# A change to a kernel

A Trainium2 kernel in raw Bass. Each change is traced through the code before it is run; then its result is given, and at the end why.

## The inputs

The reference program's inputs, by name, type and shape:

~~~text
x: float32 [512, 768]
src: int32 [8704]
dst: int32 [8704]
edge_type_3: int32 [8704]
edge_type_4: int32 [8704]
L0_gnn_W1: float32 [768, 6144]
L0_gnn_a_src1: float32 [8, 768]
L0_gnn_a_dst1: float32 [8, 768]
L0_gnn_b1: float32 [6144]
L0_gnn_W2: float32 [6144, 768]
L0_gnn_a_src2: float32 [1, 768]
L0_gnn_a_dst2: float32 [1, 768]
L0_gnn_b2: float32 [768]
L1_gnn_W1: float32 [3, 768, 768]
L1_gnn_q1: float32 [768, 4]
L1_gnn_k1: float32 [768, 4]
L1_gnn_b1: float32 [768]
L1_gnn_W2: float32 [3, 768, 768]
L1_gnn_q2: float32 [768, 1]
L1_gnn_k2: float32 [768, 1]
L1_gnn_b2: float32 [768]
L2_gnn_W1: float32 [4, 768, 768]
L2_gnn_root1: float32 [768, 768]
L2_gnn_b1: float32 [768]
L2_gnn_W2: float32 [4, 768, 768]
L2_gnn_root2: float32 [768, 768]
L2_gnn_b2: float32 [768]
L2_gnn_W3: float32 [4, 768, 768]
L2_gnn_root3: float32 [768, 768]
L2_gnn_b3: float32 [768]
L3_gnn_W1: float32 [768, 768]
L3_gnn_b1: float32 [768]
L3_gnn_W2: float32 [768, 768]
L3_gnn_b2: float32 [768]
~~~

## The kernel

This version passes the check below. Parts that the changes do not touch are left out, as marked.

~~~python
from contextlib import ExitStack
import concourse.bass as bass
import numpy as np
from concourse import mybir
F32 = mybir.dt.float32
F32R = mybir.dt.float32r
BF16 = mybir.dt.bfloat16
F16 = mybir.dt.float16
I16 = mybir.dt.int16
I32 = mybir.dt.int32
ALU = mybir.AluOpType
ACT = mybir.ActivationFunctionType
P = 128
N = 512
# ... lines 15 to 23 left out
CH = E // P
NEG = -1.0e30
EPS_SOFTMAX = 1e-16
EPS_NORM = 1e-5
SLOPE = 0.2
ROUND = 1.5 * 2.0 ** 23
HIDDEN_ROWS = (2, 3, 5)
SLOT3 = 4
TOTAL = 7
BIG = 4096.0
def early_loads(nc, ctx):
    early = ctx.enter_context(nc.sbuf_tensor("early", [P, NB * D + 8 * HW], F32))
    raw_in = [ctx.enter_context(nc.semaphore(f"raw_in{p}")) for p in range(3)]
    res_in = ctx.enter_context(nc.semaphore("res_in"))
    stored = ctx.enter_context(nc.semaphore("stored"))
    last_stored = ctx.enter_context(nc.semaphore("last_stored"))
    counted = ctx.enter_context(nc.semaphore("counted"))
    total_stored = ctx.enter_context(nc.semaphore("total_stored"))
    wkq = ctx.enter_context(nc.sbuf_tensor("wkq", [P, KB, 2, 3 * 8], F32R))
    kq_cols = ctx.enter_context(nc.sbuf_tensor("kq_cols", [P, KB, 8], F32))
    hidden_bias = ctx.enter_context(nc.sbuf_tensor("hidden_bias", [P, 3, KB], F32))
    ident = ctx.enter_context(nc.sbuf_tensor("ident", [P, P], F32))
    return {"early": (early, raw_in, res_in), "stores": (stored, last_stored), "counted": counted, "total_stored": total_stored, "ident": ident, "wkq": wkq, "kq_cols": kq_cols, "hidden_bias": hidden_bias}
def split_early(early):
    acc = early[:, 0:NB * D].rearrange("p (m f) -> p m f", m=NB)
    w_raw = early[:, NB * D:NB * D + 6 * HW].rearrange("p (t a f) -> p t a f", t=3, a=2)
    hv = early[:, NB * D + 6 * HW:NB * D + 8 * HW].rearrange("p (a f) -> p a f", a=2)
    return acc, w_raw, hv
WT_PIECES = 2 * 3
WT_GROUPS = 3 * WT_PIECES // 2
EARLY_TILES = 4
HEAD_R = 1
LAST_R = 2
BUCKETS = 8
CHUNKS = CH + BUCKETS - 1
# ... lines 59 to 65 stand in the diff
    return i // 6, i % 6 // 2, i % 2
def grid(step):
    return step * ROUND
def count_edges(nc, shared, x, weights, edges, counts, masks, flag):
    shared["edges"] = edges
def count_and_weigh(nc, shared, x, weights, attn1, bias_rows, counts, masks, flag):
    edges, wkq, hidden_bias = shared["edges"], shared["wkq"], shared["hidden_bias"]
    with ExitStack() as ctx:
        def sb(name, shape, dt):
            return ctx.enter_context(nc.sbuf_tensor(name, shape, dt))
        def sem(name):
            return ctx.enter_context(nc.semaphore(name))
        early, raw_in, res_in = shared["early"]
        ident_f = shared["ident"]
        kq_cols = shared["kq_cols"]
        wt_raw = early[:, 0:WT_PIECES * 2 * HW].rearrange("p (i c) -> p i c", i=WT_PIECES)
        wt_cols = early[:, WT_PIECES * 2 * HW:WT_PIECES * 2 * HW + 2 * N].rearrange("p (g c) -> p g c", g=2)
        key_first = sb("key_first", [P, CHUNKS, P], F16)
        with nc.sbuf_tensor("chunk_hot", [P, CH, CW], F16) as chunk_hot:
            pass
# ... lines 86 to 91 stand in the diff
        kind_part = sb("kind_part", [P, CH], F32)
        in_bucket = sb("in_bucket", [P, BUCKETS, CH], F16)
        place_parts = sb("place_parts", [P, BUCKETS, CH], F32)
        place = sb("place", [P, CH], F32)
        chunk_up = sb("chunk_up", [P, CH], F32)
        chunk_of = sb("chunk_of", [P, CH, 2], F16)
        slot_of = sb("slot_of", [P, CH, 2], F16)
        dst_field = sb("dst_field", [P, CH, 2], F16)
        src_field = sb("src_field", [P, CH, 2], F16)
        bucket_i = sb("bucket_i", [P, BUCKETS], I32)
# ... lines 102 to 108 stand in the diff
            pass
        has_first = sb("has_first", [P, BUCKETS, N], BF16)
        has_second = sb("has_second", [P, BUCKETS, N], BF16)
        total = sb("total", [P, NB, N], I16)
        part_count = sb("part_count", [P, NB, N], I16)
        with nc.sbuf_tensor("fields_hot", [P, CH, 2, CW], F16) as fields_hot:
            pass
        tally = [sb(f"tally{i}", [P, BUCKETS, N], I16) for i in range(3)]
        ident_b = sb("ident_b", [P, P], BF16)
        most = sb("most", [P, 1], F32)
        neg_i = sb("neg_i", [P, N], I32)
        neg_node = sb("neg_node", [P, N], F16)
        pos_i = sb("pos_i", [P, 192], I32)
        pos = sb("pos", [P, 192], F16)
        ones_h = sb("ones_h", [P, P], F16)
# ... lines 124 to 133 stand in the diff
        dst_up = sb("dst_up", [P, CW], F32)
        neg_dst = sb("neg_dst", [P, CW], F32)
        kind3 = sb("kind3", [P, CW], F32)
        kind4 = sb("kind4", [P, CW], F32)
        dst_hot = sb("dst_hot", [P, CHUNKS, N], F16)
        ps = ctx.enter_context(nc.psum_tensor("count_ps", [P, 8, N], F32))
        prefix = ps[:, 0:2, 0:BUCKETS // 2 * CH].rearrange("p a (k c) -> p a k c", k=BUCKETS // 2)
        sums = ps[0:CH, 2, 0:2 * BUCKETS].rearrange("p (k w) -> p k w", w=2)
        totals = ps[:, 2, 64:64 + BUCKETS]
        sorted_fields = ps[:, 3, 0:2 * CW].rearrange("p (a c) -> p a c", a=2)
        edges_in = sem("edges_in")
        setup = sem("setup")
        iota_done = sem("iota_done")
        const_done = sem("const_done")
        sums_ready = sem("sums_ready")
        ident_done = sem("ident_done")
        bucket_ready = sem("bucket_ready")
        sums_done = sem("sums_done")
        sums_copied = sem("sums_copied")
        prefix_done = sem("prefix_done")
        route_ready = sem("route_ready")
        routed = sem("routed")
        decoded = sem("decoded")
        banks_ready = sem("banks_ready")
        first_keys = sem("first_keys")
        second_keys = sem("second_keys")
        third_keys = sem("third_keys")
        dst_ready = sem("dst_ready")
        counted = shared["counted"]
        act_read = sem("act_read")
        dve_read = sem("dve_read")
        first_stored = sem("first_stored")
# ... lines 166 to 181 left out
        def store_half(queue, slot, matrix, h, signal):
            for q in range(2):
                queue.dma_start(counts[slot, 64 * q:64 * (q + 1)], matrix[64 * h:64 * (h + 1), q:BUCKETS:2]).then_inc(signal, 16)
# ... lines 185 to 187 left out
        def _(sp):
# ... lines 189 to 199 left out
            acc, w_raw, _ = split_early(early)
            sp.wait_ge(wt_turned, 6)
            sp.dma_start(acc, x).then_inc(res_in, 16)
            sp.wait_ge(wt_turned, WT_GROUPS)
            sp.wait_ge(wk_done, 1)
            for p in range(3):
                sp.dma_start(w_raw[:, p], weights[0, p]).then_inc(raw_in[p], 16)
            sp.wait_ge(act_read, ACT_BANKS)
            sp.wait_ge(dve_read, BUCKETS - ACT_BANKS)
            store_half(sp, SLOT3, tally[0], 0, first_stored)
            store_half(sp, SLOT3 + 1, tally[0], 1, first_stored)
            sp.wait_ge(first_stored, 64)
            sp.dma_start(total[:], counts[SLOT3]).then_inc(parts_in, 16)
            sp.dma_start(part_count[:], counts[SLOT3 + 1]).then_inc(parts_in, 16)
            sp.wait_ge(act_read, 2 * ACT_BANKS)
            sp.wait_ge(dve_read, 2 * (BUCKETS - ACT_BANKS))
            store_half(sp, SLOT3 + 2, tally[1], 0, second_stored)
            store_half(sp, 0, tally[1], 1, second_stored)
            sp.wait_ge(total_part, 1)
            sp.wait_ge(second_stored, 64)
            sp.dma_start(part_count[:], counts[SLOT3 + 2]).then_inc(third_in, 16)
            sp.wait_ge(hidden_in, 16 * 3)
            sp.wait_ge(total_done, 1)
            sp.dma_start(counts[TOTAL], total[:]).then_inc(total_stored, 16)
        @block.gpsimd
        def _(pool):
            nc.gpsimd.iota(bucket_i[:], pattern=[[64, BUCKETS]], base=0, channel_multiplier=0).then_inc(iota_done, 1)
            nc.gpsimd.memset(before_f[:], 1.0).then_inc(const_done, 1)
            pool.wait_ge(const_done, 1)
            nc.gpsimd.affine_select(out=before_f[:], in_=before_f[:], compare_op=ALU.is_gt, fill=0.0, base=0,
                                    pattern=[[1, P]], channel_multiplier=-1).then_inc(const_done, 1)
            nc.gpsimd.memset(ident_f[:], 0.0).then_inc(const_done, 1)
            pool.wait_ge(const_done, 3)
            nc.gpsimd.affine_select(out=ident_f[:], in_=ident_f[:], compare_op=ALU.not_equal, fill=1.0, base=0,
# ... lines 234 to 240 stand in the diff
                return nc.scalar.activation(dst, src, ACT.Copy)
            def copy_weights(g):
                act.wait_ge(wt_turned, g + 1)
                copy(wt_cols[:, g % 2], ps[:, 4 + g % 2]).then_inc(wt_copied, 1)
            act.wait_ge(sums_ready, 1)
            act.wait_ge(sums_done, 1)
            copy(column_sums[0:CH], sums[:, :, 0]).then_inc(sums_copied, 1)
            for g in range(WT_GROUPS):
                copy_weights(g)
            act.wait_ge(wk_done, 1)
            copy(wk_rows, ps[0:8, 6:8, :].rearrange("p b n -> p (b n)")[:, 0:D]).then_inc(wk_copied, 1)
            act.wait_ge(wk_turned, 1)
            copy(wkq[:, :, 0, 0:8], ps[:, 4, 0:8 * KB].rearrange("p (k v) -> p k v", k=KB)).then_inc(wkq_hi, 1)
            for i in range(2):
                act.wait_ge(counted, i + 1)
                for b in range(ACT_BANKS):
                    copy(tally[i][:, b], ps[:, b]).then_inc(act_read, 1)
        @block.vector
        def _(dve):
            n = [0]
            def step(ins):
                n[0] += 1
                ins.then_inc(setup, 1)
                dve.wait_ge(setup, n[0])
            def later(ins):
                n[0] += 1
                ins.then_inc(setup, 1)
# ... lines 268 to 273 stand in the diff
            step(nc.vector.tensor_scalar(bucket_f[:], bucket_f[:], grid(64.0), None, ALU.add))
            dve.wait_ge(const_done, 2)
            step(nc.vector.tensor_copy(before_h[:], before_f[:]))
            dve.wait_ge(edges_in, 16)
            step(nc.vector.tensor_copy(edge_f[:, 0], edge_i[:, 0]))
            step(nc.vector.tensor_scalar(bucket_up[:], edge_f[:, 0], -31.5, grid(64.0), ALU.add, ALU.add))
            nc.vector.tensor_tensor(in_bucket[:], bucket_up[:].unsqueeze(1).to_broadcast([P, BUCKETS, CH]),
                                    bucket_f[:].unsqueeze(2).to_broadcast([P, BUCKETS, CH]), ALU.is_equal).then_inc(bucket_ready, 1)
            later(nc.vector.tensor_copy(edge_f[:, 1:4], edge_i[:, 1:4]))
            step(nc.vector.scalar_tensor_tensor(low_src[:], bucket_up[:], -grid(64.0), edge_f[:, 0], ALU.add, ALU.subtract))
            nc.vector.scalar_tensor_tensor(dst_field[:], edge_f[:, 3].unsqueeze(2).to_broadcast([P, CH, 2]), 512.0,
                                           edge_f[:, 1].unsqueeze(2).to_broadcast([P, CH, 2]), ALU.mult, ALU.add).then_inc(setup, 1)
            n[0] += 1
            step(nc.vector.scalar_tensor_tensor(kind_part[:], edge_f[:, 2], 64.0, low_src[:], ALU.mult, ALU.subtract))
            later(nc.vector.tensor_scalar(src_field[:], kind_part[:].unsqueeze(2).to_broadcast([P, CH, 2]), 1.0, None, ALU.add))
            dve.wait_ge(iota_done, 4)
            later(nc.vector.tensor_copy(pos[:], pos_i[:]))
            later(nc.vector.tensor_copy(neg_node[:], neg_i[:]))
            later(nc.vector.tensor_copy(chunk_f[:], chunk_i[:]))
            dve.wait_ge(ident_done, 1)
            later(nc.vector.tensor_copy(ident_b[:], ident_f[:]))
            dve.wait_ge(prefix_done, 1)
            step(nc.vector.tensor_scalar(bases[:, 0, 4:], totals, grid(128.0), -grid(128.0), ALU.add, ALU.add))
            for i in range(3):
                shift = 1 << i
                step(nc.vector.tensor_tensor(bases[:, i + 1, 4:], bases[:, i, 4:], bases[:, i, 4 - shift:4 + BUCKETS - shift], ALU.add))
            for k in range(BUCKETS):
                ins = nc.vector.scalar_tensor_tensor(place_parts[:, k], prefix[:, k // 4, k % 4], bases[:, 3, 3 + k:4 + k],
                                                     in_bucket[:, k], ALU.add, ALU.mult)
                later(ins)
            dve.wait_ge(setup, n[0])
            step(nc.vector.tensor_reduce(place[:], place_parts[:].rearrange("p k c -> p c k"), mybir.AxisListType.X, ALU.add))
            step(nc.vector.tensor_scalar(chunk_up[:], place[:], -63.5, grid(128.0), ALU.add, ALU.add))
            later(nc.vector.tensor_scalar(chunk_of[:], chunk_up[:].unsqueeze(2).to_broadcast([P, CH, 2]), -grid(128.0), 1.0 / 128.0,
                                          ALU.add, ALU.mult))
            step(nc.vector.scalar_tensor_tensor(slot_of[:], chunk_up[:].unsqueeze(2).to_broadcast([P, CH, 2]), -grid(128.0),
                                                place[:].unsqueeze(2).to_broadcast([P, CH, 2]), ALU.add, ALU.subtract))
            def row_pairs(row, columns, width):
                return row.rearrange("p (s w) -> p s w", w=2).unsqueeze(1).to_broadcast([P, columns, width // 2, 2])
            def column_pairs(pairs, columns, width):
                return pairs.unsqueeze(2).to_broadcast([P, columns, width // 2, 2])
            def hot(out, row, pairs, columns, width, op=ALU.is_equal):
                return nc.vector.tensor_tensor(out.rearrange("p c (s w) -> p c s w", w=2), row_pairs(row, columns, width),
                                               column_pairs(pairs, columns, width), op)
            wide_piece = CH // ROUTE_PIECES
            for i in range(ROUTE_PIECES):
                part = slice(i * wide_piece, (i + 1) * wide_piece)
                later(hot(slot_hot[:, part], neg_node[:, 0:P], slot_of[:, part], wide_piece, P))
                step(hot(chunk_hot[:, part], pos[:, 0:CW], chunk_of[:, part], wide_piece, CW))
                chunks = chunk_hot[:, part].rearrange("p c (s w) -> p c s w", w=2)
                for a, field in enumerate((dst_field, src_field)):
# ... lines 325 to 334 stand in the diff
            dve.wait_ge(routed, 1)
            later(nc.vector.tensor_scalar(key_pair3[:], sorted_fields[:, 1].unsqueeze(2).to_broadcast([P, CW, 2]), -1.0, None, ALU.add))
            later(nc.vector.tensor_scalar(dst_up[:], sorted_fields[:, 0], -255.5, grid(512.0), ALU.add, ALU.add))
            step(nc.vector.tensor_scalar(key3[:], sorted_fields[:, 1], -1.0, None, ALU.add))
            later(nc.vector.scalar_tensor_tensor(neg_dst[:], dst_up[:], -grid(512.0), sorted_fields[:, 0], ALU.add, ALU.subtract))
            nc.vector.tensor_scalar(kind3[:], key3[:], -31.5, grid(64.0), ALU.add, ALU.add).then_inc(decoded, 1)
            dve.wait_ge(setup, n[0])
            def first_hot(i):
                part = slice(i * KEY_PIECE, (i + 1) * KEY_PIECE)
                hot(key_first[:, part], pos[:, 0:P], key_pair3[:, part], KEY_PIECE, P).then_inc(first_keys, 1)
            def second_hot(i):
                part = slice(i * KEY_PIECE, (i + 1) * KEY_PIECE)
                hot(key_second[:, part, 0:64], pos[:, P:192], key_pair3[:, part], KEY_PIECE, 64)
                hot(key_second[:, part, 64:P], pos[:, 0:64], key_pair4[:, part], KEY_PIECE, 64).then_inc(second_keys, 1)
            def third_hot(i):
                part = slice(i * KEY_PIECE, (i + 1) * KEY_PIECE)
                hot(key_first[:, part], pos[:, 64:192], key_pair4[:, part], KEY_PIECE, P).then_inc(third_keys, 1)
            def read_banks(i):
                dve.wait_ge(counted, i + 1)
                for b in range(ACT_BANKS, BUCKETS):
                    nc.vector.tensor_copy(tally[i][:, b], ps[:, b]).then_inc(dve_read, 1)
            first_hot(0)
            for i in range(KEY_PIECES):
                for c in range(i * KEY_PIECE, (i + 1) * KEY_PIECE):
                    nc.vector.tensor_scalar(dst_hot[:, c], neg_node[:], neg_dst[:, c:c + 1], None, ALU.is_equal).then_inc(dst_ready, 1)
                if i + 1 < KEY_PIECES:
                    first_hot(i + 1)
                if i == 0:
                    dve.wait_ge(decoded, 1)
                    step(nc.vector.tensor_scalar(kind3[:], kind3[:], -grid(64.0), 0.0, ALU.add, ALU.max))
                    later(nc.vector.tensor_tensor(key3[:], key3[:], kind3[:], ALU.subtract))
                    step(nc.vector.tensor_scalar(kind4[:], dst_up[:], -grid(512.0), 0.125, ALU.add, ALU.mult))
                    step(nc.vector.tensor_tensor(key_pair4[:], key3[:].unsqueeze(2).to_broadcast([P, CW, 2]),
                                                 kind4[:].unsqueeze(2).to_broadcast([P, CW, 2]), ALU.add))
# ... lines 369 to 373 left out
            dve.wait_ge(dve_read, BUCKETS - ACT_BANKS)
# ... lines 375 to 381 left out
            dve.wait_ge(dve_read, 2 * (BUCKETS - ACT_BANKS))
# ... lines 383 to 387 left out
            step(nc.vector.tensor_reduce(most[:], total[:], mybir.AxisListType.XY, ALU.max))
            dve.wait_ge(wkq_lo, 1)
        @block.tensor
        def _(pe):
            half = BUCKETS // 2 * CH
# ... lines 393 to 396 left out
            for k in range(BUCKETS):
# ... lines 398 to 400 left out
            for k in range(BUCKETS):
                nc.tensor.matmul(prefix[:, k // 4, k % 4], column_sums[0:CH, k:k + 1].to_broadcast([CH, P]), before_h[0:CH, 0:CH],
# ... lines 403 to 415 left out
                mm.then_inc(wt_turned, 1)
            def weigh_weights(g):
                pe.wait_ge(wt_copied, g + 1)
                for unit in range(2 * g, 2 * g + 2):
                    i, ft = unit // 3, unit % 3
                    _, t, n = piece_at(i)
                    column = (t % 2) * 2 * P
                    end = n == 1 and ft == 2
                    mm = nc.tensor.matmul(ps[0:8, 6 + t // 2, column:column + 2 * P], kq_cols[:, 3 * n + ft, :],
                                          wt_cols[:, g % 2, (unit % 2) * 2 * P:(unit % 2 + 1) * 2 * P],
                                          start=(n == 0 and ft == 0), stop=end)
                    if end and t == 2:
                        mm.then_inc(wk_done, 1)
            pe.wait_ge(ident_done, 1)
            pe.wait_ge(kq_in, 16 * KB)
            for g in range(WT_GROUPS + 1):
                if g < WT_GROUPS:
                    turn_weights(g)
                if g >= 1:
                    weigh_weights(g - 1)
            def route(i):
                pe.wait_ge(route_ready, i + 1)
                for c in range(i * CH // ROUTE_PIECES, (i + 1) * CH // ROUTE_PIECES):
                    mm = nc.tensor.matmul(sorted_fields, slot_hot[:, c], fields_hot[:, c], start=(c == 0), stop=(c == CH - 1),
                                          skip_group_check=True)
                if i == ROUTE_PIECES - 1:
                    mm.then_inc(routed, 1)
            for i in range(ROUTE_PIECES):
                route(i)
                if i == ROUTE_PIECES - 2:
                    pe.wait_ge(wk_copied, 1)
                    for k in range(KB):
# ... lines 448 to 474 stand in the diff
                    pe.wait_ge(wkq_lo, 1)
                if b != 3:
# ... lines 477 to 483 stand in the diff
                        pe.wait_ge(act_read, i * ACT_BANKS + b + 1)
                    else:
# ... lines 486 to 494 stand in the diff
BLOCK_ORDER = (0, 4, 1, 5, 2, 6, 3, 7)
SD_BASE = (0, 4, 9, 13)
FIRST_BANK = (2, 3, 6, 7, 0, 1, 2, 3)
FIRST_SIDE = 3
LAST_SIDE = 2
LAST_BANK = (4, 6, 7, 0, 1, 2, 3, 4)
GCN_BANK = (0, 1, 4, 5, 6, 7)
HEAD_STEPS = 20
TURN_BLOCK = 32
W_AT = 84
PIECES = [(0, slice(0, P)), (1, slice(0, 64)), (1, slice(64, P)), (2, slice(0, P)),
          (3, slice(0, P)), (4, slice(0, 64)), (4, slice(64, P)), (5, slice(0, P))]
def tile_at(h, s):
    return W_AT + 12 * h + s + 2 * max(h - 1, 0) + (1 if h and s > 6 else 0) + (1 if h and s > 9 else 0)
def relational_items():
    items = []
    for h in range(HEADS1):
        for s in range(REL3 * NB):
            items.append((h, s, None))
            if h and s in (6, 9):
                items.append((h - 1, None, s // 9))
    return items + [(HEADS1 - 1, None, 0), (HEADS1 - 1, None, 1)]
def graph_layers(nc, shared, x, weights, attn0, attn1, attn2, bias_cols, bias_rows, counts, masks, flag, kept, out):
    PASSES = 2 * WEIGHT_BLOCKS
    count_and_weigh(nc, shared, x, weights, attn1, bias_rows, counts, masks, flag)
    wkq, hidden_bias = shared["wkq"], shared["hidden_bias"]
    with ExitStack() as ctx:
        def sb(name, shape, dt):
            return ctx.enter_context(nc.sbuf_tensor(name, shape, dt))
        def sem(name):
            return ctx.enter_context(nc.semaphore(name))
        with nc.sbuf_tensor("last_raw", [P, WT_PIECES, 2, HW], F32) as last_raw:
# ... lines 527 to 578 left out
        flag_sb = sb("flag_sb", [1, 1], I32)
# ... lines 580 to 613 left out
        ps = ctx.enter_context(nc.psum_tensor("ps", [P, 8, N], F32))
        def turned_masks(m):
            return ps[:, 4 + m].bitcast(BF16).rearrange("p (b h n) -> p h b n", b=BUCKETS, h=2)
        def last_masks(i):
            return ps[:, 4 + i].bitcast(BF16).rearrange("p (m n) -> p m n", m=2)
        def first_rows(m):
            return mask_rows[:, 0:2, m].rearrange("p h (b n) -> p h b n", b=BUCKETS)
# ... lines 621 to 696 left out
        step = sem("step")
# ... lines 698 to 717 left out
        def _(sp):
            def load_pass(j):
                for p in range(3):
                    sp.wait_ge(w_low, j * 3 + (p - 2))
                    sp.dma_start(w_raw[:, p], weights[bass.ds(j, 1), p]).then_inc(raw_in[p], 16)
            def load_piece(i):
                _, t, n = piece_at(i)
# ... lines 725 to 732 left out
            for h in range(2):
                for q in range(2):
                    sp.dma_start(counts[1 + h, 64 * q:64 * (q + 1)], tally[64 * h:64 * (h + 1), q:BUCKETS:2]).then_inc(stored, 16)
            load_pass(1)
            sp.dma_start(parts4[:, 0], counts[0]).then_inc(fourth_in, 16)
            sp.wait_ge(stored, 64)
            for i in range(2):
                sp.dma_start(parts4[:, 1 + i], counts[1 + i]).then_inc(fourth_in, 16)
            sp.wait_ge(total_stored, 16)
            sp.dma_start(count16[0], counts[TOTAL]).then_inc(cnt_in, 16)
# ... lines 743 to 749 left out
            sp.dma_start(counts[REL4 - 1], parts4[:, 0]).then_inc(last_stored, 16)
# ... lines 751 to 760 left out
            for i in range(WT_PIECES):
                _, t, n = piece_at(i)
# ... lines 763 to 766 left out
        def _(pool):
            def low_of(dst, whole, high):
                return nc.gpsimd.tensor_tensor(dst, whole, high.bitcast(F32), ALU.subtract)
            def weights_low(slot, count):
                for p in range(3):
                    pool.wait_ge(w_high, count + (p + 1))
# ... lines 773 to 778 left out
            for i, first in enumerate((0, 24, 64, 88)):
                pool.wait_ge(sel_done, i + 1)
                nc.gpsimd.affine_select(out=sel_f, in_=sel_f, compare_op=ALU.not_equal, fill=1.0, base=-first,
                                        pattern=[[-1, 24]], channel_multiplier=1).then_inc(sel_done, 1)
# ... lines 783 to 831 left out
        def _(pe):
# ... lines 833 to 857 left out
            def spread_uv():
                nc.tensor.matmul(ps[:, 7, :], pick[:, 0:1].to_broadcast([4, P]), q_rows, start=True, stop=True)
                nc.tensor.matmul(ps[:, 6, :], pick[:, 1:2].to_broadcast([4, P]), q_rows, start=True, stop=True).then_inc(misc_done, 1)
            def turn(count, ready=None, free=None):
                for f in range(KB):
                    if free is not None and f < 4:
                        pe.wait_ge(free[f // 2], f % 2 + 1)
                    if f >= 4:
                        pe.wait_ge(turn_lo, count + f - 3)
# ... lines 867 to 872 left out
            turn(0, free=(last_read, middle_read))
            def turn_weights(g, base=0):
                if g >= 2:
                    pe.wait_ge(wt_copied, base + g - 1)
                for unit in range(2 * g, 2 * g + 2):
                    i, ft = unit // 3, unit % 3
                    if ft == 0 and base == 0:
                        pe.wait_ge(wt_in[i % 4], 16 * (i // 4 + 1))
                    raw = last_raw[:, i] if base else wt_raw[:, i % 4]
# ... lines 882 to 885 left out
            def weigh_weights(g, base=0):
                pe.wait_ge(wt_copied, base + g + 1)
                for unit in range(2 * g, 2 * g + 2):
                    i, ft = unit // 3, unit % 3
                    _, t, n = piece_at(i)
# ... lines 891 to 987 left out
            def turn_masks(m):
                for b in range(BUCKETS):
                    mm = nc.tensor.transpose(ps[:, 4 + m].bitcast(BF16)[:, b * P:(b + 1) * P], has_first[:, b, m * P:(m + 1) * P], ident_b[:])
                mm.then_inc(mask_turned, 1)
            def turn_last_masks(m):
                pe.wait_ge((mask_act, mask_dve)[m // 2], 1)
                for b in range(BUCKETS):
# ... lines 995 to 1122 left out
            turn(KB, ready=0)
# ... lines 1124 to 1143 left out
            def spread_relation(i):
# ... lines 1145 to 1148 left out
                nc.tensor.matmul(ps[:, (7, 4)[i % 2], :], sel[0:112, v:v + 1].to_broadcast([112, P]), alpha[0:112, :],
# ... lines 1150 to 1155 left out
            def spread_one(g, w):
                v = 2 * g + w
                return nc.tensor.matmul(ps[:, 6 + g % 2, :], sel[0:48, v:v + 1].to_broadcast([48, P]), alpha[0:48, :],
# ... lines 1159 to 1285 left out
            def turn_back(ready, count):
                pe.wait_ge(ready, count + 1)
                for m in range(NB):
                    mm = nc.tensor.transpose(ps[:, SUM_BANK[count % KB], m * P:(m + 1) * P], cols[:, count % KB, m * P:(m + 1) * P], ident[:])
                mm.then_inc(back_done, 1)
            pe.wait_ge(flag_ready, 1)
            many = pe.value_load(flag_sb[0:1, 0:1], min_val=0, max_val=1)
# ... lines 1293 to 1370 left out
            turn(KB * 2, ready=NB)
# ... lines 1372 to 1413 left out
        def _(act):
# ... lines 1415 to 1422 left out
            def copy_tile(j, m, n, q, dst, first=False, lows=None, dots_done=None, direct=False):
                act.wait_ge(prod_done, j * 4 + (m + 1))
                if not first and not direct:
# ... lines 1426 to 1431 left out
            def copy_rows(count, width, bank=6):
                act.wait_ge(misc_done, count)
                copy(q_rows[0:width, :], ps[0:width, bank, :]).then_inc(q_ready, 1)
            def copy_v(count):
                act.wait_ge(misc_done, count)
# ... lines 1437 to 1440 left out
            def copy_uv(count, target):
                act.wait_ge(misc_done, count)
# ... lines 1443 to 1454 left out
            def turn(count):
                for f in range(KB):
                    act.wait_ge(turn_done, count + f + 1)
# ... lines 1458 to 1462 left out
            turn(0)
            split_high(1, 1, wait=False)
            def copy_weights(first, end, base=0):
                for g in range(first, end):
                    act.wait_ge(wt_turned, base + g + 1)
                    copy(wt_cols[g % 2], ps[:, 4 + g % 2, :]).then_inc(wt_copied, 1)
            def head(h, parity, j_rows, j_out, with_next, with_last):
                if with_next:
# ... lines 1471 to 1489 left out
                    act.dma_start(vec, attn0[bass.ds(h + 2, 1)].partition_broadcast(P)).then_inc(vec_in, 16)
# ... lines 1491 to 1516 left out
                for f in range(KB + 1):
                    if f < KB:
                        elu_exponential(h * 10 + (4 + f), f % 2, y_tiles[f % 3], b_cols[:, bass.ds(h * KB + f, 1)])
# ... lines 1520 to 1576 left out
            turn(KB)
# ... lines 1578 to 1603 left out
            for r in range(REL3):
                for u in range(8):
                    n, m = u // 4, u % 4
                    t = 8 * r + u
                    if t == 7:
                        act.wait_ge(max_done, 13)
                        act.dma_start(mask[:], masks[3]).then_inc(mask_in, 16)
                        for i in range(REL3):
                            act.dma_start(count16[i], counts[SLOT3 + i]).then_inc(cnt_in, 16)
# ... lines 1613 to 1630 left out
            def exponentials(r, first=0, end=NB + 1):
                for s in range(first, end):
# ... lines 1633 to 1639 left out
            for r in range(REL3):
                for u in range(8):
# ... lines 1642 to 1649 left out
                    copy_tile(38 + 2 * r + n, m, n, 88 + 8 * r + u, rows[r], first=True, lows=24 + 8 * r + u)
# ... lines 1651 to 1677 left out
            act.dma_start(cnt16, counts[0]).then_inc(cnt_in, 16)
# ... lines 1679 to 1701 left out
            turn(KB * 2)
# ... lines 1703 to 1705 left out
            load_count(1, counts[1])
# ... lines 1707 to 1711 left out
            def rows_back(count):
                f = count % KB
                act.wait_ge(back_done, count + 1)
# ... lines 1715 to 1728 left out
            for layer in range(3):
# ... lines 1730 to 1733 left out
                for r in range(REL4):
                    edge_high(4 * layer + r, cols_y[r % 2])
                    if r + 1 < REL4:
                        count_high(4 * layer + r + 2)
                        load_count(4 * layer + r + 2, counts[TOTAL if layer == 2 and r == 2 else (r + 2) % REL4])
# ... lines 1739 to 1744 left out
                    else:
                        count_high(4 * layer + 5)
                        load_count(4 * layer + 5, counts[1])
# ... lines 1748 to 1776 left out
        def _(dve):
            base, local = [0], [0]
            def mark(ins):
                local[0] += 1
                ins.then_inc(step, 1)
            def wait_steps():
                dve.wait_ge(step, base[0] + local[0])
            def wait_all_but_one():
                dve.wait_ge(step, base[0] + (local[0] - 1))
# ... lines 1786 to 1791 left out
            def dot(scratch, a, b, start, total):
                return nc.vector.tensor_tensor_reduce(out=scratch, in0=a, in1=b, scale=1.0, scalar=start,
                                                      op0=ALU.mult, op1=ALU.add, accum_out=total)
            def f32(ap):
                return ap.bitcast(F32)
            def turn(count):
                for f in range(KB):
                    dve.wait_ge(turn_hi, count + f + 1)
# ... lines 1800 to 1818 left out
            def source_columns(term, scaled=None, h=0):
                high, low_part = kc[:, h, :, 0], kc[:, h, :, 1]
                mark(nc.vector.tensor_copy(high.bitcast(F32R), term))
                if scaled is not None:
                    nc.vector.tensor_scalar(scaled[0], term, 1.0 - SLOPE, None, ALU.mult)
                    nc.vector.tensor_scalar(scaled[1], term, SLOPE, None, ALU.mult)
# ... lines 1825 to 1836 left out
            def leaky(z):
                wait_steps()
                mark(nc.vector.scalar_tensor_tensor(z, z, SLOPE, z, ALU.mult, ALU.max))
                wait_steps()
            def without_edges(z):
                mark(nc.vector.scalar_tensor_tensor(z, z, 0.01 * NEG, z, ALU.is_gt, ALU.mult))
                wait_steps()
            def u_and_v(target, largest, u, v, parts):
                mark(sub(u, target, largest))
                mark(nc.vector.scalar_tensor_tensor(v, target, SLOPE, largest, ALU.mult, ALU.subtract))
# ... lines 1847 to 1852 left out
            def exponent(w, slot, source, u, v, first=False):
                if not first:
                    dve.wait_ge(x_mid, w - 1)
                nc.vector.scalar_tensor_tensor(xt[:, slot], u, source, v, ALU.add, ALU.max).then_inc(x_pre, 1)
            def weigh(w, slot, y, count, before=None):
# ... lines 1858 to 1860 left out
                nc.vector.scalar_tensor_tensor(y, xt[:, slot], 1.0, count, ALU.min, ALU.mult).then_inc(x_mid, 1)
# ... lines 1862 to 1864 left out
            def elu_start(read, slot, y, bank, bias, before, part=slice(0, P)):
                dve.wait_ge(x_lo, before)
                nc.vector.tensor_tensor(y[part], bank[part], r_den[part], ALU.mult).then_inc(agg_read, 1)
# ... lines 1868 to 1873 left out
            def invert_columns(turned_row, guard, op):
# ... lines 1875 to 1879 left out
                return nc.vector.transpose(turned_row, den_cols[:].unsqueeze(2).to_broadcast([P, N // TURN_BLOCK, TURN_BLOCK]))
# ... lines 1881 to 1889 left out
            turn(0)
# ... lines 1891 to 1895 left out
            mark(nc.vector.tensor_scalar(pick_f[:, 1:2], pick_f[:, 0:1], -1.0, 1.0, ALU.mult, ALU.add))
# ... lines 1897 to 1915 left out
            def prob_slot(h, parity, s, with_last=True):
                if s < NB:
                    exponent(h * 10 + s, s % 2, ks[:, parity, 0, s:s + 1], ps[:, 7, :], v_bc[:], first=not with_last and s < 2)
# ... lines 1919 to 1930 left out
            def small_uv(h, parity, first=False):
                target = al[:, parity, 1]
                maxima(h * 5 + 2, mx, h + 1, None if first else h * 10)
# ... lines 1934 to 1937 left out
            def head(h, parity, j_rows, j_out, with_next, with_last):
                if with_next:
# ... lines 1940 to 1942 left out
                    for u in range(8):
                        rows_tile(h + 1, 1 - parity, u)
                        if u == (2 if with_last else 3):
                            dve.wait_ge(rows_ready, h * 8 + 8 + (3 if with_last else 4))
                            small_uv(h, parity, first=not with_last)
# ... lines 1948 to 1967 left out
                for s in range(KB + 2):
                    if s < KB:
                        dve.wait_ge(agg_done, h * 6 + (s + 1))
                        elu_start(h * 6 + s, s % 2, y_tiles[s % 3], ps[:, 4 + s % 2, :],
                                  b_cols[:, bass.ds(h * KB + s, 1)], h * 10 + (4 + max(s - 2, 0)))
# ... lines 1973 to 1983 left out
            for u in range(8):
                rows_tile(0, 0, u)
                if u in (5, 7):
                    dve.wait_ge(mask_turned, u - 3)
                    nc.vector.tensor_scalar(first_rows(u - 4), turned_masks(u - 4), 1.0, -NEG,
                                            ALU.subtract, ALU.mult).then_inc(mask_dve, 1)
# ... lines 1990 to 1992 left out
            nc.vector.tensor_scalar(mask_rows[:, 2, 2:4], last_masks(1), 1.0, -NEG, ALU.subtract, ALU.mult).then_inc(mask_dve, 1)
# ... lines 1994 to 1997 left out
            mark(nc.vector.tensor_reduce(waited[0:1, :], ps[0:1, 7, 0:P], mybir.AxisListType.X, ALU.max))
            wait_steps()
            nc.vector.tensor_scalar(flag_sb[:], waited[0:1, :], BIG, None, ALU.is_ge).then_inc(flag_ready, 1)
# ... lines 2001 to 2009 left out
            base[0], local[0] = local[0], 0
            first_steps = base[0]
            for i in range(3):
                for odd in range(2):
                    base[0], local[0] = i * (2 * HEAD_STEPS) + (first_steps + odd * HEAD_STEPS), 0
# ... lines 2015 to 2017 left out
            base[0], local[0] = first_steps + 6 * HEAD_STEPS, 0
# ... lines 2019 to 2043 left out
            def read_denominators(misc, first):
                dve.wait_ge(misc_done, misc)
                bank = ps[:, 5, 0:2 * NB:2]
                if first:
# ... lines 2048 to 2071 left out
            def block_norm(layer, tile, after=None, order=None):
                def finish(m):
# ... lines 2074 to 2076 left out
                    nc.vector.tensor_scalar(acc[:, m, :], acc[:, m, :], stat[:, m, 0:1], sd[:, 1, m:m + 1],
                                            ALU.subtract, ALU.mult).then_inc(acc_ready, 1)
# ... lines 2079 to 2094 left out
            def attention_rows(u):
# ... lines 2096 to 2099 left out
                nc.vector.scalar_tensor_tensor(acc[:, m, part], ps[:, FIRST_BANK[i], 0:HW], zc[:, 1, m:m + 1], resid0[:, m, part],
                                               ALU.mult, ALU.add).then_inc(row_read, 1)
                dve.wait_ge(row_read, i + 1)
            def relation_rows(u):
# ... lines 2104 to 2108 left out
                nc.vector.scalar_tensor_tensor(acc[:, m, part], ps[:, LAST_BANK[i], 0:HW], zc[:, 1, m:m + 1], acc[:, m, part],
                                               ALU.mult, ALU.add).then_inc(row_read, 1)
# ... lines 2111 to 2120 left out
            turn(KB)
# ... lines 2122 to 2135 left out
            def scale_sources(r, heads):
                span = slice(0, heads)
                for i, by in enumerate((1.0 - SLOPE, SLOPE)):
                    nc.vector.tensor_scalar(ks1[:, i, r, span], al1[:, 0, r, span], by, None, ALU.mult)
            dve.wait_ge(alpha_hi, 1)
            sub(alpha[64:112, :], ps[0:48, 6, :], f32(alpha[0:48, :])).then_inc(alpha_lo, 1)
            for i in range(REL3 * HEADS1):
# ... lines 2143 to 2148 left out
                if i == 0:
# ... lines 2150 to 2154 left out
                    for s, by in enumerate((1.0 - SLOPE, SLOPE)):
                        mark(nc.vector.tensor_scalar(ks1[:, s], al1[:, 0], by, None, ALU.mult))
# ... lines 2157 to 2212 left out
            def greatest(r):
                mark(nc.vector.tensor_tensor(mx1[:, r, 0], mx1[:, r - 1, 0], mx1[:, r, 0], ALU.max))
                wait_steps()
                mark(nc.vector.scalar_tensor_tensor(mx[:], mx1[:, r, 0], 0.01 * NEG, mx1[:, r, 0], ALU.is_gt, ALU.mult))
                wait_steps()
            def probabilities(r, first=0, end=NB + 1):
                dve.wait_ge(vb_ready, 22 + r)
                w0 = 140 + 4 * r
                for s in range(first, end):
# ... lines 2222 to 2276 left out
            mark(nc.vector.tensor_tensor(zc[:, 0], zc[:, 0], mx1[:, 1, 0], ALU.mult))
# ... lines 2278 to 2280 left out
            nc.vector.tensor_tensor(mx1[:, 1, 0], mx1[:, 1, 0], zc[:, 1], ALU.mult).then_inc(fade_scaled, 1)
            block_norm(1, relation_rows, order=BLOCK_ORDER)
            turn(KB * 2)
# ... lines 2284 to 2288 left out
            def edge_tiles(number, scale, dst, banks=(4, 5) * 3):
                for f in range(KB + 1):
                    t = number * KB + f
                    if f < KB:
# ... lines 2293 to 2295 left out
                        nc.vector.tensor_tensor(xt[:, f % 2], ps[:, banks[f], :], scale, ALU.mult).then_inc(y_done, 1)
# ... lines 2297 to 2299 left out
            def rows_back(count):
                f = count % KB
                dve.wait_ge(back_hi, count + 1)
# ... lines 2303 to 2305 left out
            def finish_columns(i, keep_columns):
                for f in range(KB + 1):
                    if f < KB:
# ... lines 2309 to 2311 left out
                        else:
                            nc.vector.tensor_tensor(cols[:, f, :], cols[:, f, :], v_bc[:], ALU.mult).then_inc(cols_scaled, 1)
# ... lines 2314 to 2357 left out
            def scaled_rest(m):
                dve.wait_ge(rows_high, NB + m + 1)
                nc.vector.scalar_tensor_tensor(rows[0][:, 1, m, :], acc[:, m, :], zc[:, 1, m:m + 1], f32(rows[0][:, 0, m, :]),
                                               ALU.mult, ALU.subtract).then_inc(rows_split, 1)
# ... lines 2362 to 2375 left out
def kernel(**inputs):
# ... lines 2377 to 2406 left out
    counts = nc.dram_tensor("counts", [8, P, NB, N], I16).ap()
    masks = nc.dram_tensor("masks", [4, P, NB, N], BF16).ap()
    flag = nc.dram_tensor("flag", [1, 1], I32).ap()
    kept = nc.dram_tensor("kept", [P, NB, D], F32).ap()
    with ExitStack() as ctx:
        shared = early_loads(nc, ctx)
        count_edges(nc, shared, dram["x_rows"], dram["weights"], dram["edges"], counts, masks, flag)
        graph_layers(nc, shared, dram["x_rows"], dram["weights"], dram["attn0"], dram["attn1"], dram["attn2"],
                     dram["bias_cols"], dram["bias_rows"], counts, masks, flag, kept, out)
    got = run_bass_kernel_spmd(nc, [arrays], core_ids=[0]).results[0]["out"]
    return got.reshape(P, NB, D).transpose(1, 0, 2).reshape(N, D)
~~~

## The check

Each version is built for the chip and then run in the instruction-level simulator with its race detector on. The run must end, and the outputs must be finite and agree with the reference within bounds. A version can fail by a data race, a semaphore race, a deadlock, NaN or inf, wrong values, a read of memory that it has not written, or a refusal by the build. The simulator fills memory that was never written with NaN and refuses most reads of bytes that still belong to an earlier tile.

## Change 1, to the kernel above

~~~diff
--- before.py
+++ after.py
@@ -59,7 +59,8 @@
 CW = CHUNKS + 1
 ROUTE_PIECES = 4
 KEY_PIECES = 5
-SMALL_BYTES = 8640
+PACKED = 4
+SMALL_BYTES = 192 + 8640
 KEY_PIECE = CHUNKS // KEY_PIECES
 ACT_BANKS = 5
 def piece_at(i):
@@ -86,6 +87,8 @@
         key_second = sb("key_second", [P, CHUNKS, P], F16)
         wk_rows = key_second[0:8, 56:68].rearrange("p c n -> p (c n)").bitcast(F32)
         edge_i = sb("edge_i", [P, 4, CH], I32)
+        digits = sb("digits", [1, CW // PACKED, PACKED], F32)
+        packed_f = sb("packed_f", [1, CW // PACKED], F32)
         edge_f = sb("edge_f", [P, 4, CH], F32)
         bucket_up = sb("bucket_up", [P, CH], F32)
         low_src = sb("low_src", [P, CH], F32)
@@ -102,7 +105,7 @@
         bucket_f = sb("bucket_f", [P, BUCKETS], F32)
         column_sums = sb("column_sums", [P, BUCKETS], F16)
         bases = sb("bases", [P, 4, 4 + BUCKETS], F32)
-        bank_i = sb("bank_i", [1, CW], I32)
+        bank_i = sb("bank_i", [1, CW // PACKED], I32)
         front = 2 * KB * N * 4 * 2
         sb("unused", [P, (front - 2 * CHUNKS * P * 2 - SMALL_BYTES) // 4], F32)
         with nc.sbuf_tensor("slot_hot", [P, CH, P], F16) as slot_hot:
@@ -124,10 +127,10 @@
         zeros_h = sb("zeros_h", [P, P], F16)
         before_f = sb("before_f", [P, P], F32)
         before_h = sb("before_h", [P, P], F16)
-        chunk_i = sb("chunk_i", [1, CHUNKS], I32)
-        chunk_f = sb("chunk_f", [1, CHUNKS], F32)
-        bank_f = sb("bank_f", [1, CHUNKS], F32)
-        past = sb("past", [1, BUCKETS - 1, CHUNKS], F32)
+        chunk_i = sb("chunk_i", [1, CW], I32)
+        chunk_f = sb("chunk_f", [1, CW], F32)
+        bank_f = sb("bank_f", [1, CW], F32)
+        past = sb("past", [1, BUCKETS - 1, CW], F32)
         key3 = sb("key3", [P, CW], F32)
         key_pair3 = sb("key_pair3", [P, CW, 2], F16)
         key_pair4 = sb("key_pair4", [P, CW, 2], F16)
@@ -234,7 +237,7 @@
                                     pattern=[[-1, P]], channel_multiplier=1).then_inc(ident_done, 1)
             nc.gpsimd.iota(pos_i[:], pattern=[[1, 192]], base=0, channel_multiplier=0).then_inc(iota_done, 1)
             nc.gpsimd.iota(neg_i[:], pattern=[[-1, N]], base=0, channel_multiplier=0).then_inc(iota_done, 1)
-            nc.gpsimd.iota(chunk_i[:], pattern=[[P, CHUNKS]], base=0, channel_multiplier=0).then_inc(iota_done, 1)
+            nc.gpsimd.iota(chunk_i[:], pattern=[[P, CW]], base=0, channel_multiplier=0).then_inc(iota_done, 1)
         @block.scalar
         def _(act):
             def copy(dst, src):
@@ -268,6 +271,8 @@
             later(nc.vector.memset(ones_h[:], 1.0))
             later(nc.vector.memset(zeros_h[:], 0.0))
             later(nc.vector.memset(column_sums[:], 63.5))
+            for j in range(PACKED):
+                later(nc.vector.memset(digits[:, :, j], float(BUCKETS ** j)))
             nc.vector.memset(bases[:], 0.0).then_inc(sums_ready, 1)
             dve.wait_ge(iota_done, 1)
             step(nc.vector.tensor_copy(bucket_f[:], bucket_i[:]))
@@ -325,10 +330,12 @@
                     ins = nc.vector.tensor_tensor(fields_hot[:, part, a].rearrange("p c (s w) -> p c s w", w=2), chunks,
                                                   column_pairs(field[:, part], wide_piece, CW), ALU.mult)
                 ins.then_inc(route_ready, 1)
-            step(nc.vector.tensor_tensor(past[:], chunk_f[:].unsqueeze(1).to_broadcast([1, BUCKETS - 1, CHUNKS]),
-                                         bases[0:1, 3, 4:3 + BUCKETS].unsqueeze(2).to_broadcast([1, BUCKETS - 1, CHUNKS]), ALU.is_ge))
+            step(nc.vector.tensor_tensor(past[:], chunk_f[:].unsqueeze(1).to_broadcast([1, BUCKETS - 1, CW]),
+                                         bases[0:1, 3, 4:3 + BUCKETS].unsqueeze(2).to_broadcast([1, BUCKETS - 1, CW]), ALU.is_ge))
             step(nc.vector.tensor_reduce(bank_f[:], past[:].rearrange("p k c -> p c k"), mybir.AxisListType.X, ALU.add))
-            nc.vector.tensor_copy(bank_i[:, 0:CHUNKS], bank_f[:]).then_inc(banks_ready, 1)
+            step(nc.vector.tensor_tensor(digits[:], digits[:], bank_f[:].rearrange("p (g j) -> p g j", j=PACKED), ALU.mult))
+            step(nc.vector.tensor_reduce(packed_f[:], digits[:], mybir.AxisListType.X, ALU.add))
+            nc.vector.tensor_copy(bank_i[:], packed_f[:]).then_inc(banks_ready, 1)
             dve.wait_ge(wkq_hi, 1)
             nc.vector.tensor_tensor(wkq[:, :, 1, 0:8], ps[:, 4, 0:8 * KB].rearrange("p (k v) -> p k v", k=KB),
                                     wkq[:, :, 0, 0:8].bitcast(F32), ALU.subtract).then_inc(wkq_lo, 1)
@@ -448,27 +455,21 @@
                         mm = nc.tensor.transpose(ps[:, 4, 8 * k:8 * (k + 1)], wk_rows[:, k * P:(k + 1) * P], ident_f[0:8, 0:8])
                     mm.then_inc(wk_turned, 1)
             pe.wait_ge(banks_ready, 1)
-            def load_banks(first):
-                count = min(8, CHUNKS - first)
-                _, values = nc.values_load_multi_w_load_instructions(
-                    bank_i[0:1, first:first + count], engines=[mybir.EngineType.PE], min_val=0, max_val=BUCKETS - 1,
-                    skip_runtime_bounds_check_because="a count of seven comparisons")
-                return values
+            _, packed = nc.values_load_multi_w_load_instructions(
+                bank_i[0:1, :], engines=[mybir.EngineType.PE], min_val=0, max_val=BUCKETS ** PACKED - 1,
+                skip_runtime_bounds_check_because="four counts of seven comparisons each")
+            def bank_of(c, turn):
+                return ((packed[c // PACKED] + turn * BUCKETS ** PACKED) // BUCKETS ** (c % PACKED)) % BUCKETS
             def clear(b):
                 nc.tensor.matmul(ps[:, b], zeros_h[0:1], neg_node[0:1], start=True, stop=True)
-            def count_round(keys, keys_ready, with_dst):
-                values, following = load_banks(0), None
+            def count_round(turn, keys, keys_ready, with_dst):
                 for c in range(CHUNKS):
-                    if c % 8 == 0 and c:
-                        values = following
                     if c % KEY_PIECE == 0:
                         pe.wait_ge(keys_ready, c // KEY_PIECE + 1)
                     if with_dst:
                         pe.wait_ge(dst_ready, c + 1)
-                    mm = nc.tensor.matmul(ps[:, bass.ds(values[c % 8], 1)], keys[:, c], dst_hot[:, c], start=False, stop=c == CHUNKS - 1,
+                    mm = nc.tensor.matmul(ps[:, bass.ds(bank_of(c, turn), 1)], keys[:, c], dst_hot[:, c], start=False, stop=c == CHUNKS - 1,
                                           skip_group_check=True)
-                    if c % 8 == 3 and c - 3 + 8 < CHUNKS:
-                        following = load_banks(c - 3 + 8)
                 mm.then_inc(counted, 1)
             for b in range(BUCKETS):
                 if b == 4:
@@ -477,7 +478,7 @@
                     clear(b)
             pe.wait_ge(decoded, 1)
             clear(3)
-            count_round(key_first, first_keys, True)
+            count_round(0, key_first, first_keys, True)
             for i in range(2):
                 for b in range(BUCKETS):
                     if b < ACT_BANKS:
@@ -486,9 +487,9 @@
                         pe.wait_ge(dve_read, i * (BUCKETS - ACT_BANKS) + b - ACT_BANKS + 1)
                     clear(b)
                 if i == 0:
-                    count_round(key_second, second_keys, False)
+                    count_round(1, key_second, second_keys, False)
                 else:
-                    count_round(key_first, third_keys, False)
+                    count_round(2, key_first, third_keys, False)
 WEIGHT_BLOCKS = 2 * HEADS0 + 2 * REL3 + 3 * (REL4 + 1) + 2
 B_ROW_AT = (1, 2, 3, 4)
 SUM_BANK = (0, 1, 2, 3, 6, 7)
~~~

### Trace

1. Hunks in order.
 - Constants: `PACKED = 4` is new and `SMALL_BYTES` grows by 192.
 - New SBUF `digits` [1, CW//4, 4] F32 and `packed_f` [1, CW//4] F32, placed after `edge_i`.
 - `bank_i` shrinks from CW to CW//4 int32.
 - `chunk_i`, `chunk_f`, `bank_f` and `past` widen from CHUNKS to CW.
 - The gpsimd iota of `chunk_i` widens likewise.
 - Vector: four memsets of `digits`, counted on `setup`.
 - Vector: `past` widens; a multiply, a reduce and the copy to `bank_i` follow, and the copy signals `banks_ready`.
 - Tensor: `load_banks` goes. One load of all of `bank_i` gives `packed`, and `bank_of(c, turn)` decodes a bank from it. The in-loop reloads are removed.
 - `count_round` gains `turn`, called with 0, 1 and 2.

2. Sizes. E is left out, so the printed lines must give it. `wk_rows` takes `key_second[0:8, 56:68]`, so CHUNKS is at least 68; its 12·128·2 = 3072 bytes are 768 F32, which fits D = 768 and KB = 6. With N = 512, `front` = 2·6·512·4·2 = 49152. The length of "unused" must not be negative, so 512·CHUNKS + 8640 ≤ 49152 and CHUNKS ≤ 79. Five key pieces need CHUNKS divisible by 5, and four route pieces need CH divisible by 4. CH = 68 fits: CHUNKS = 75, CW = 76, KEY_PIECE = 15. Then CW // PACKED = 19 exactly, so 19·4 = 76 and the rearrange with `j=PACKED` divides.

3. Is the 192 right? The old small tensors are summed with each rounded up to 32 bytes. `edge_i`, `edge_f` and `in_bucket` are 1088 each, 3264 together. `place_parts` is 2176. Nine tensors of 272 round to 288 each, 2592. `bucket_i` and `bucket_f` are 32 each, `column_sums` 16 rounds to 32, `bases` is 192, and `bank_i` 304 rounds to 320. The total is 3264 + 2176 + 2592 + 64 + 32 + 192 + 320 = 8640, the old constant exactly. New: `digits` 304 rounds to 320, `packed_f` 76 to 96, `bank_i` 76 to 96. The change is 320 + 96 + 96 − 320 = 192. The constant agrees, "unused" keeps 49152 − 38400 − 8832 = 1920 bytes, and everything behind `front` starts where it did.

4. Does the widened `past` still fit? `chunk_i`, `chunk_f` and `bank_f` go from 300 to 304 bytes, all still 320. `past` goes from 2100 (2112 rounded) to 7·76·4 = 2128 (2144 rounded), so 32 bytes are added. Sum:
 - with HW = 384 and NB = 4, `early` 24576, `wkq` 1152, `kq_cols` 192, `hidden_bias` 96 and `ident` 512 make 26528;
 - `front` 49152 gives 75680;
 - `has_first` and `has_second` 16384 give 92064;
 - `total` and `part_count` 8192 give 100256;
 - three tallies of 8192 give 124832;
 - `ident_b` through `before_h` 5792 give 130624;
 - the chunk rows 960 and `past` 2144 give 133728;
 - seven key rows of 320 give 135968;
 - `dst_hot` 76800 gives 212768.
 The Trainium skill's SBUF page gives 224 KiB active less 16 KiB of descriptor scratch, about 208 KiB, or 212992 bytes. On these sums 224 bytes are left. It closes, narrowly; a hidden reservation of more than 224 bytes would break it, and none is printed.

5. Are all elements written before they are read? The memsets write `digits[:, :, j]` for j = 0..3 with 1, 8, 64 and 512, covering all 76. The iota now writes `chunk_i` for 76 entries, the last being 75·128 = 9600, signalled on `iota_done`. The vector queue has `dve.wait_ge(iota_done, 4)` before the copy to `chunk_f`. There are four iotas (bucket, pos, neg, chunk), all needed for 4. The 76th `past` column is therefore finite, and its bank count is between 0 and 7.

6. Vector order. The Trainium skill's VectorE page warns that a same-engine read after write needs a semaphore. The memsets and the `chunk_f` copy go through `later`, which adds to `n`. The `step` on `past` waits for `setup` to reach `n[0]`, but that wait follows the `past` instruction itself, so what orders its inputs? Many `step` calls stand between the `chunk_f` copy and `past`, for example `step(nc.vector.tensor_reduce(place[:], ...))`, and each waits for the full count. `bases` row 3 was itself a `step`. Then `bank_f`, `digits` and `packed_f` are each produced under `step`, and the final copy to `bank_i` follows a wait. The `digits` multiply writes in place, on the same elements with the same pattern, so no partial overlap exists. No gap is found here.

7. Does the extra count upset another `setup` user? The waits use the running `n[0]`, so four memsets and the two added steps shift every later target equally. The memsets precede `sums_ready` in the queue but do not alter what it signals.

8. Values. For chunks 0..3 with banks a, b, c, d, the packed value is a + 8b + 64c + 512d, at most 4095. F32 is exact and the conversion to int32 is exact. `max_val=BUCKETS ** PACKED - 1` is 4095. Decode: c = 0, turn 0 gives packed[0] % 8 = a. A middle one, c = 38, turn 1: packed[9], k = 2, (p + 4096) // 64 % 8; 4096/64 = 64 is a multiple of 8, so the digit is unaffected. The last, c = 74, turn 2: packed[18], k = 2, 8192/64 = 128, again a multiple of 8. For k = 3, 4096/512 = 8 also vanishes. The bank stays in 0..7, so the slice `ps[:, bass.ds(..., 1)]` stays in bounds.

9. Does PE read `bank_i` safely? `pe.wait_ge(banks_ready, 1)` stands before the single load, and the copy to `bank_i` carries that increment. No printed line rewrites `bank_i`. The old loads used a lookahead set, so up to 12 values were live; now 19 are live over three rounds, plus short temporaries. Can the builder hold them? The Trainium skill does not say how many registers an engine has. The added `turn` term gives each round its own expressions, so a decoded digit need not stay live between rounds. Floor division and remainder by powers of eight on a register value are the new build demand; no printed line forbids them.

10. Count rounds. The removed reloads carried no semaphores. `keys_ready`, `dst_ready` and `counted` are unchanged: pieces begin at c = 0, 15, 30, 45, 60, and `mm.then_inc(counted, 1)` still follows the 75th matmul. Clears before each round still wait on `act_read` and `dve_read`. The first round still has `clear(3)` after `decoded`.

11. Weighing. Arithmetic, initialisation, ordering and padding all agree. The riskiest new access is the single PE load of 19 packed words, closed by `pe.wait_ge(banks_ready, 1)`. What is left is a build refusal, from register pressure or from the narrow SBUF margin, and neither is shown by a printed line. The forecast is a pass.

Verdict before the run: it passes the check (chance of passing: 82 in 100).

### Result

The version passed the check. It also gave the right result on a Trainium2 chip.

## Why change 1 passed

A near version was refused by the build:

~~~text
AssertionError: ran out of SBUF while allocating tensor dst_hot (dt.float16[128, 75, 512]); need 76800B, have 76464B (base=152880, top=229344)
  line 2415, in kernel: graph_layers(nc, shared, dram["x_rows"], dram["weights"], dram["attn0"], dram["attn1"], dram["attn2"],
  line 520, in graph_layers: count_and_weigh(nc, shared, x, weights, attn1, bias_rows, counts, masks, flag)
  line 141, in count_and_weigh: dst_hot = sb("dst_hot", [P, CHUNKS, N], F16)
  line 76, in sb: return ctx.enter_context(nc.sbuf_tensor(name, shape, dt))
~~~

From that version to this one (the hunks that bear on the fault; 4 others are left out):

~~~diff
--- before.py
+++ after.py
@@ -61,5 +61,5 @@
 KEY_PIECES = 5
 PACKED = 4
-SMALL_BYTES = -224 + 8640
+SMALL_BYTES = 192 + 8640
 KEY_PIECE = CHUNKS // KEY_PIECES
 ACT_BANKS = 5
@@ -88,4 +88,6 @@
         wk_rows = key_second[0:8, 56:68].rearrange("p c n -> p (c n)").bitcast(F32)
         edge_i = sb("edge_i", [P, 4, CH], I32)
+        digits = sb("digits", [1, CW // PACKED, PACKED], F32)
+        packed_f = sb("packed_f", [1, CW // PACKED], F32)
         edge_f = sb("edge_f", [P, 4, CH], F32)
         bucket_up = sb("bucket_up", [P, CH], F32)
@@ -129,6 +131,4 @@
         chunk_f = sb("chunk_f", [1, CW], F32)
         bank_f = sb("bank_f", [1, CW], F32)
-        digits = sb("digits", [1, CW // PACKED, PACKED], F32)
-        packed_f = sb("packed_f", [1, CW // PACKED], F32)
         past = sb("past", [1, BUCKETS - 1, CW], F32)
         key3 = sb("key3", [P, CW], F32)
~~~

The narrowest place is SBUF. The rule comes from the message: `dst_hot` needs 76800 bytes below top=229344.

The near version set `SMALL_BYTES` to 8416, which matched only the shrunken `bank_i`, and allocated `digits` and `packed_f` after `bank_f`, behind the `front` region. Rounded to 32 bytes they take 320 + 96 = 416, so the base before `dst_hot` was 152880 and it had 76464 bytes, 336 too few.

This version allocates both right after `edge_i`, inside `front`. `SMALL_BYTES = 192 + 8640` makes "unused" 49152 − 38400 − 8832 = 1920 bytes, against 2336 before, so the padding absorbs the 416. The base before `dst_hot` falls to a computed 152464, which rounds up to a start of 152480, and its end to 229280, 64 bytes under the top. Against the kernel before the change, only `past` grows behind `front`, from 2112 to 2144 bytes.

The arithmetic also holds. `packed` is at most 4095, and `turn * BUCKETS ** PACKED` adds multiples of 4096, which vanish under `% BUCKETS` for every digit. The near version did not test this, since that build stopped at allocation.

The trace in hindsight. Steps 3 and 4 decided it: the padding absorbs the new tensors.

Step 3, "everything behind `front` starts where it did", is false for the tensors after `past`: they start 32 bytes later, as step 4 itself adds.

Step 4, "224 bytes are left", is false: 229344 − 229280 leaves 64. Its sum agrees, but its limit of 212992 misses 128 bytes ahead of the kernel's tensors and 32 at the top.

Step 7, "shift every later target equally", is false: targets shift by 4 up to the `past` reduce and by 6 after the two added steps.

Step 10, "Clears before each round still wait on `act_read` and `dve_read`", is false: the first round's clears have no such wait printed.

Step 2 inferred E; the message's 75 confirms CHUNKS. The pass settles step 9's register and expression doubts for this build.

To carry over. When small tensors are added to a kernel whose SBUF is nearly full, check on which side of a compensating pad they are allocated and that the pad constant changes by their rounded sizes.
